# A change to a kernel

A Trainium2 kernel in Tile for eight cores. Each change is traced through the code before it is run; then its result is given, and at the end why.

## The inputs

From the reference program:

~~~python
kernel_name = 'mk_cond_resid_d4_seqx_r2_b9a6c9'
~~~

The reference program's inputs, by name, type and shape, before any split over the cores:

~~~text
x: bfloat16 [128, 128, 2048]
cond_128: bfloat16 [128, 128]
fside_S_0: bfloat16 [128]
L0_cond_weight: bfloat16 [128, 32, 9]
L0_cond_c_weight: bfloat16 [128, 128]
L1_cond_W0: bfloat16 [128, 128]
L1_cond_b0: bfloat16 [128]
L1_cond_W1: bfloat16 [128, 128]
L1_cond_b1: bfloat16 [128]
L1_cond_W2: bfloat16 [128, 8]
L1_cond_b2: bfloat16 [8]
L1_cond_weight: bfloat16 [8, 128, 128, 1]
L1_cond_bias_k: bfloat16 [8, 128]
L2_cond_W0: bfloat16 [128, 128]
L2_cond_b0: bfloat16 [128]
L2_cond_W1: bfloat16 [128, 128]
L2_cond_b1: bfloat16 [128]
L2_cond_W2: bfloat16 [128, 8]
L2_cond_b2: bfloat16 [8]
L2_cond_weight: bfloat16 [8, 128, 128, 1]
L2_cond_bias_k: bfloat16 [8, 128]
L3_cond_weight: bfloat16 [128, 32, 9]
L3_cond_c_weight: bfloat16 [128, 128]
~~~

## The kernel

This version passes the check below.

~~~python
import ml_dtypes
import numpy as np
from concourse import bass, mybir
from concourse.libnrt import ArmIdentity, get_dma_mask_from_physical
NB = 18
NSLOT = 2
NARMS = 128
L = 2048
BF = mybir.dt.bfloat16
F32 = mybir.dt.float32
ACTF = mybir.ActivationFunctionType
ALU = mybir.AluOpType
ET = mybir.EngineType
def input_shard_spec():
    return {}
def _routes():
    arms = [ArmIdentity(k, n=NARMS) for k in range(NARMS)]
    phys = {a.logical: a for a in arms}
    return arms, phys
def kernel(tc, ins, outs):
    nc = tc.nc
    out = outs[0]
    x = ins["x"]
    ident_np = np.eye(128, dtype=np.float32).astype(ml_dtypes.bfloat16)
    ident_dram = nc.inline_tensor(ident_np, name="ident_const")
    from contextlib import ExitStack
    es = ExitStack()
    with es:
        pool = es.enter_context(tc.tile_pool(name="keep", bufs=1))
        work = es.enter_context(tc.tile_pool(name="work", bufs=2))
        pbig = es.enter_context(tc.tile_pool(name="pbig", bufs=6, space=bass.MemoryType.PSUM))
        psml = es.enter_context(tc.tile_pool(name="psml", bufs=2, space=bass.MemoryType.PSUM))
        pid = nc.partition_id()
        rbuf = pool.tile([128, NSLOT, 7, L], BF, name="rbuf")
        o_t = [pool.tile([128, L], BF, name=f"o{i}") for i in range(NB)]
        T_t = [pool.tile([128, 4, L + 8], BF, name=f"T{i}") for i in range(2)]
        P_t = [pool.tile([128, 4, 514], BF, name=f"P{i}") for i in range(2)]
        def bsel(r):
            return pid * 2 + r if r < 2 else pid * 16 + (r - 2)
        def load_x(r):
            T = T_t[r % 2]
            src = x[bass.ds(bsel(r), 1), :, :].rearrange("o (g c) l -> c (o g) l", g=4)
            for k in range(4):
                nc.sync.dma_start(out=T[k * 32 : (k + 1) * 32, :, 4 - k : 4 - k + L], in_=src)
        ident = pool.tile([128, 128], BF, name="ident")
        nc.scalar.dma_start(out=ident[:], in_=ident_dram[:])
        cond = pool.tile([NB, 128], BF, name="cond")
        nc.sync.dma_start(out=cond[0:2, :], in_=ins["cond_128"][bass.ds(pid * 2, 2), :])
        nc.sync.dma_start(out=cond[2:NB, :], in_=ins["cond_128"][bass.ds(pid * 16, 16), :])
        W0, W1, W2, b0, b1, b2r, wk, bk = {}, {}, {}, {}, {}, {}, {}, {}
        for i, ln in ((0, "L1"), (1, "L2")):
            W0[i] = pool.tile([128, 128], BF, name=f"W0_{i}")
            nc.scalar.dma_start(out=W0[i][:], in_=ins[f"{ln}_cond_W0"][:, :])
            W1[i] = pool.tile([128, 128], BF, name=f"W1_{i}")
            nc.scalar.dma_start(out=W1[i][:], in_=ins[f"{ln}_cond_W1"][:, :])
            W2[i] = pool.tile([128, 8], BF, name=f"W2_{i}")
            nc.scalar.dma_start(out=W2[i][:], in_=ins[f"{ln}_cond_W2"][:, :])
            b2r[i] = pool.tile([1, 8], BF, name=f"b2r_{i}")
            nc.scalar.dma_start(out=b2r[i][:], in_=ins[f"{ln}_cond_b2"][:].unsqueeze(0))
            bk[i] = pool.tile([8, 128], BF, name=f"bk_{i}")
            nc.scalar.dma_start(out=bk[i][:], in_=ins[f"{ln}_cond_bias_k"][:, :])
        colb = pool.tile([128, 8], BF, name="colb")
        colf = pool.tile([128, 8], F32, name="colf")
        for j, nm in enumerate(["L1_cond_b0", "L2_cond_b0", "L1_cond_b1", "L2_cond_b1", "fside_S_0"]):
            nc.gpsimd.dma_start(out=colb[:, j : j + 1], in_=ins[nm][:].unsqueeze(1))
        nc.vector.tensor_copy(colf[:, 0:5], colb[:, 0:5])
        load_x(0)
        wn = {}
        cw = {}
        for i, ln in ((0, "L0"), (1, "L3")):
            wn[i] = pool.tile([128, 32, 9], BF, name=f"wn_{i}")
            nc.sync.dma_start(out=wn[i][:], in_=ins[f"{ln}_cond_weight"][:, :, :])
            cw[i] = pool.tile([128, 128], BF, name=f"cw_{i}")
            nc.sync.dma_start(out=cw[i][:], in_=ins[f"{ln}_cond_c_weight"][:, :])
        for i, ln in ((0, "L1"), (1, "L2")):
            wk[i] = pool.tile([128, 8, 128], BF, name=f"wk_{i}")
            nc.sync.dma_start(
                out=wk[i][:], in_=ins[f"{ln}_cond_weight"][:, :, :, :].rearrange("k o i u -> o k (i u)")
            )
        for T in T_t:
            nc.gpsimd.memset(T[:, :, 0:4], 0.0)
            nc.gpsimd.memset(T[:, :, L : L + 8], 0.0)
        for P in P_t:
            nc.gpsimd.memset(P[:, :, 0:1], 0.0)
            nc.gpsimd.memset(P[:, :, 513:514], 0.0)
        def ps_small(shape, dt, name):
            return psml.tile(shape, dt, name=name, tag="psml")
        S = pool.tile([128, 4, 32], BF, name="S")
        for g in range(4):
            q = slice(32 * g, 32 * g + 32)
            nc.vector.tensor_copy(S[q, :, :], ident[q, q].unsqueeze(1).broadcast_to([32, 4, 32]))
        G = pool.tile([128, 4], F32, name="G")
        nc.vector.memset(G[:], 0.0)
        for g in range(4):
            nc.vector.memset(G[32 * g : 32 * g + 32, g : g + 1], 1.0)
        ones = pool.tile([NB, 128], F32, name="ones")
        nc.vector.memset(ones[:], 1.0)
        onesb = pool.tile([1, NB], BF, name="onesb")
        nc.vector.memset(onesb[:], 1.0)
        pt = ps_small([128, NB], BF, "pt")
        nc.tensor.transpose(pt[:], cond[:], ident[0:NB, 0:NB])
        condT = pool.tile([128, NB], BF, name="condT")
        nc.vector.tensor_copy(condT[:], pt[:])
        ph = ps_small([128, 2, NB], F32, "ph")
        for i in (0, 1):
            nc.tensor.matmul(ph[:, i, :], lhsT=W0[i][:], rhs=condT[:], start=True, stop=True)
        h1 = pool.tile([128, 2, NB], BF, name="h1")
        for i in (0, 1):
            nc.scalar.activation(h1[:, i, :], ph[:, i, :], ACTF.Gelu, bias=colf[:, i : i + 1])
        ph2 = ps_small([128, 2, NB], F32, "ph2")
        for i in (0, 1):
            nc.tensor.matmul(ph2[:, i, :], lhsT=W1[i][:], rhs=h1[:, i, :], start=True, stop=True)
        h2 = pool.tile([128, 2, NB], BF, name="h2")
        for i in (0, 1):
            nc.scalar.activation(h2[:, i, :], ph2[:, i, :], ACTF.Gelu, bias=colf[:, 2 + i : 3 + i])
        pl = ps_small([NB, 2, 8], F32, "pl")
        for i in (0, 1):
            nc.tensor.matmul(pl[:, i, :], lhsT=h2[:, i, :], rhs=W2[i][:], start=True, stop=False)
            nc.tensor.matmul(pl[:, i, :], lhsT=onesb[:], rhs=b2r[i][:], start=False, stop=True)
        nmax = pool.tile([NB, 2], F32, name="nmax")
        nc.vector.tensor_reduce(nmax[:], pl[:], axis=mybir.AxisListType.X, op=ALU.max, negate=True)
        ex = pool.tile([NB, 2, 8], F32, name="ex")
        sm = pool.tile([NB, 2], F32, name="sm")
        for i in (0, 1):
            nc.scalar.activation(
                ex[:, i, :], pl[:, i, :], ACTF.Exp, bias=nmax[:, i : i + 1], accum_out=sm[:, i : i + 1]
            )
        rs = pool.tile([NB, 2], F32, name="rs")
        nc.vector.reciprocal(rs[:], sm[:])
        att = pool.tile([NB, 2, 8], F32, name="att")
        attb = pool.tile([NB, 2, 8], BF, name="attb")
        for i in (0, 1):
            nc.vector.tensor_scalar(att[:, i, :], ex[:, i, :], rs[:, i : i + 1], None, op0=ALU.mult)
        nc.vector.tensor_copy(attb[:], att[:])
        D = pool.tile([NB, 2, NB, 8], F32, name="D")
        for i in (0, 1):
            nc.vector.tensor_tensor(
                D[:, i, :, :],
                att[:, i, :].unsqueeze(1).broadcast_to([NB, NB, 8]),
                ident[0:NB, 0:NB].unsqueeze(2).broadcast_to([NB, NB, 8]),
                op=ALU.mult,
            )
        pa = ps_small([128, 2 * NB * 8], F32, "pa")
        nc.tensor.matmul(pa[:], lhsT=ones[:], rhs=D[:].rearrange("p a b c -> p (a b c)"), start=True, stop=True)
        abc = pool.tile([128, 2, NB, 8], F32, name="abc")
        nc.vector.tensor_copy(abc[:].rearrange("p a b c -> p (a b c)"), pa[:])
        pT = ps_small([8, 2, NB], BF, "pT")
        for i in (0, 1):
            nc.tensor.transpose(pT[:, i, :], attb[:, i, :], ident[0:NB, 0:NB])
        attT = pool.tile([8, 2, NB], BF, name="attT")
        nc.vector.tensor_copy(attT[:], pT[:])
        pb = ps_small([128, 2, NB], F32, "pb")
        for i in (0, 1):
            nc.tensor.matmul(pb[:, i, :], lhsT=bk[i][:], rhs=attT[:, i, :], start=True, stop=True)
        b1v = pool.tile([128, NB], BF, name="b1v")
        nc.vector.tensor_copy(b1v[:], pb[:, 0, :])
        b2v = pool.tile([128, NB], F32, name="b2v")
        nc.vector.tensor_copy(b2v[:], pb[:, 1, :])
        Wt = [pool.tile([128, 3, 128], BF, name="Wt0"), pool.tile([128, 12, 128], BF, name="Wt3")]
        for i, t0s in ((0, [0, 4, 8]), (1, list(range(-3, 9)))):
            wp = pool.tile([128, 16, 32], BF, name=f"wp_{i}")
            nc.gpsimd.memset(wp[:, 0:3, :], 0.0)
            nc.gpsimd.memset(wp[:, 12:16, :], 0.0)
            nc.gpsimd.tensor_copy(wp[:, 3:12, :], wn[i][:].rearrange("p c t -> p t c"))
            for a in range(0, len(t0s), 4):
                n = min(4, len(t0s) - a)
                pw = ps_small([128, n, 128], BF, "pw")
                for b in range(n):
                    t0 = t0s[a + b] + 3
                    nc.tensor.transpose(
                        pw[:, b, :], wp[:, t0 : t0 + 4, :].rearrange("p t c -> p (t c)"), ident[:]
                    )
                nc.vector.tensor_copy(Wt[i][:, a : a + n, :], pw[:])
        I4 = S[0:32, :, :].rearrange("p a b -> p (a b)")
        nc.vector.tensor_tensor(Wt[0][0:32, 1, :], Wt[0][0:32, 1, :], I4, op=ALU.add)
        for jp in range(4):
            q = slice(32 * jp, 32 * jp + 32)
            v = Wt[1][q, 4 - jp + 3, :]
            nc.vector.tensor_tensor(v, v, S[q, :, :].rearrange("p a b -> p (a b)"), op=ALU.add)
        pc = ps_small([128, 2, 128], BF, "pc")
        for i in (0, 1):
            nc.tensor.transpose(pc[:, i, :], cw[i][:], ident[:])
        cwT = pool.tile([128, 2, 128], BF, name="cwT")
        nc.vector.tensor_copy(cwT[:], pc[:])
        pbb = ps_small([128, 2, NB], F32, "pbb")
        for i in (0, 1):
            nc.tensor.matmul(pbb[:, i, :], lhsT=cwT[:, i, :], rhs=condT[:], start=True, stop=True)
        bias = pool.tile([128, 2, NB], F32, name="bias")
        nc.vector.tensor_scalar(bias[:], pbb[:], colf[:, 4:5], None, op0=ALU.add)
        w2T = pool.tile([128, 8, 128], BF, name="w2T")
        for a in (0, 4):
            pw = ps_small([128, 4, 128], BF, "pw2")
            for b in range(4):
                nc.tensor.transpose(pw[:, b, :], wk[1][:, a + b, :], ident[:])
            nc.vector.tensor_copy(w2T[:, a : a + 4, :], pw[:])
        def mm4(o, lhsT, rhs):
            for g in range(4):
                q = slice(32 * g, 32 * g + 32)
                nc.tensor.matmul(o[q], lhsT=lhsT[:, q], rhs=rhs, start=True, stop=True)
        def mix_mats(r):
            mats = []
            for i, w in ((0, wk[0]), (1, w2T)):
                acc = work.tile([128, 128], F32, name=f"acc{i}")
                m = work.tile([128, 128], BF, name=f"m{i}")
                for k in range(8):
                    nc.vector.scalar_tensor_tensor(
                        m[:] if k == 7 else acc[:],
                        w[:, k, :],
                        abc[:, i, r, k : k + 1],
                        ident[:] if k == 0 else acc[:],
                        op0=ALU.mult,
                        op1=ALU.add,
                    )
                mats.append(m)
            pm = ps_small([128, 128 + 8], F32, "pm")
            mm4(pm[:, 0:128], mats[0], mats[1][:])
            mm4(pm[:, 128:129], mats[1], b1v[:, r : r + 1])
            MT = work.tile([128, 128], BF, name="MT")
            nc.scalar.copy(MT[:], pm[:, 0:128])
            t = work.tile([128, 1], F32, name="t")
            nc.vector.tensor_tensor(t[:], pm[:, 128:129], b2v[:, r : r + 1], op=ALU.add)
            r4 = work.tile([128, 4], BF, name="r4")
            nc.vector.tensor_scalar(r4[:], G[:], t[:], None, op0=ALU.mult)
            p4 = ps_small([128, 4], F32, "p4")
            mm4(p4[:], S[:].rearrange("p a b -> p (a b)"), r4[:])
            bm = work.tile([128, 4], F32, name="bm")
            nc.vector.tensor_copy(bm[:], p4[:])
            return MT, bm
        def evac(eng, o, i, b):
            if eng == "A":
                nc.scalar.activation(o, i, ACTF.Identity, bias=b)
            else:
                nc.vector.tensor_scalar(o, i, b, None, op0=ALU.add)
        def pbig_tile(name):
            return pbig.tile([128, 512], F32, name=name, tag="pbig")
        def conv0(r):
            T = T_t[r % 2]
            y = work.tile([128, 4, 512], BF, name="y")
            for c in range(4):
                ps = pbig_tile("ps0")
                for q in range(3):
                    for g in range(4):
                        nc.tensor.matmul(
                            ps[32 * g : 32 * g + 32, :],
                            lhsT=Wt[0][:, q, 32 * g : 32 * g + 32],
                            rhs=T[:, g, c * 512 + 4 * q : c * 512 + 4 * q + 512],
                            start=q == 0,
                            stop=q == 2,
                        )
                evac(
                    "AADA"[c],
                    y[:, :, c * 128 : (c + 1) * 128].rearrange("p j m -> p m j"),
                    ps[:].rearrange("p (m j) -> p m j", j=4),
                    bias[:, 0, r : r + 1],
                )
            return y
        def mix(r, y, MT, bm):
            P = P_t[r % 2]
            for g in range(4):
                ps = pbig_tile("ps1")
                for j in range(4):
                    nc.tensor.matmul(
                        ps[32 * j : 32 * j + 32, :],
                        lhsT=MT[:, 32 * g : 32 * g + 32],
                        rhs=y[:, j, :],
                        start=True,
                        stop=True,
                    )
                evac("ADAA"[g], P[:, g, 1:513], ps[:], bm[:, g : g + 1])
        def conv3(r):
            P = P_t[r % 2]
            ov = o_t[r][:].rearrange("p (m j) -> p m j", j=4)
            for jp in range(4):
                ps = pbig_tile("ps3")
                for s in range(3):
                    t0 = 4 * (s - 1) - jp + 4 + 3
                    for g in range(4):
                        nc.tensor.matmul(
                            ps[32 * g : 32 * g + 32, :],
                            lhsT=Wt[1][:, t0, 32 * g : 32 * g + 32],
                            rhs=P[:, g, s : s + 512],
                            start=s == 0,
                            stop=s == 2,
                        )
                evac("ADAA"[jp], ov[:, :, jp], ps[:], bias[:, 1, r : r + 1])
        def batches(lo, hi):
            for r in range(lo, hi):
                if r + 1 < hi:
                    load_x(r + 1)
                MT, bm = mix_mats(r)
                y = conv0(r)
                if r > lo:
                    conv3(r - 1)
                mix(r, y, MT, bm)
            conv3(hi - 1)
        arms, phys = _routes()
        with tc.collective(replica_groups=[list(range(8))], shared_outs=[rbuf[:]], sems=2 * NSLOT) as cc:
            recv, credit = cc.sems[:NSLOT], cc.sems[NSLOT:]
            batches(0, 2)
            with tc.If(pid > 0):
                load_x(2)
                batches(2, NB)
            for arm in tc.SwitchCoreId(engines=[ET.Pool, ET.SP], n=NARMS):
                rank = arm.logical % 8
                base = arm.logical - rank
                root = phys[base]
                if rank != 0:
                    mask = get_dma_mask_from_physical(int(arm), int(root))
                    for r in range(NB):
                        s = r % NSLOT
                        if r >= NSLOT:
                            cc.wait_inc(credit[s], 1, block_collective=True)
                        cc.remote_dma(
                            rbuf[:, s, rank - 1, :],
                            o_t[r][:],
                            remote_sem=recv[s],
                            pid=root.pa.pnc,
                            routing_id=root.pa.rid,
                            dma_engine_mask=mask,
                        )
                else:
                    peers = [phys[base + p] for p in range(1, 8)]
                    tot = sum(bin(get_dma_mask_from_physical(int(q), int(arm))).count("1") for q in peers)
                    for r in range(2):
                        nc.sync.dma_start(out=out[r, :, :], in_=o_t[r][:])
                    for r in range(NB):
                        s = r % NSLOT
                        cc.wait_inc(recv[s], tot, acquire=[rbuf[:, s, :, :]])
                        for p in range(1, 8):
                            b = 2 * p + r if r < 2 else 16 * p + r - 2
                            nc.sync.dma_start(out=out[b, :, :], in_=rbuf[:, s, p - 1, :])
                        if r + NSLOT < NB:
                            for q in peers:
                                m = get_dma_mask_from_physical(int(arm), int(q))
                                cc.remote_sem_update(
                                    credit[s],
                                    pid=q.pa.pnc,
                                    routing_id=q.pa.rid,
                                    dma_engine_mask=m & -m,
                                    release=[rbuf[:, s, :, :]],
                                )
~~~

## The check

Each version is built for the chip and then run in the instruction-level simulator with its race detector on. The run must end, and the outputs must be finite and agree with the reference within bounds. A version can fail by a data race, a semaphore race, a deadlock, NaN or inf, wrong values, a read of memory that it has not written, or a refusal by the build. The simulator fills memory that was never written with NaN and refuses most reads of bytes that still belong to an earlier tile. Tile gives a tile its slot at its first write; tiles of one tag take their slots in the order in which the code first writes them, while other ready work may be reordered; a deadlock over slots is found when the kernel is built. The race detector takes semaphore waits and drains, with what follows from them, as order. Queue order serves between TensorE's matmuls and transposes, except in the row-tile case below; on another engine it does not order a compute instruction's write after an earlier compute instruction's read, whatever the distance. It also counts as data races, when nothing orders them, two engines on one PSUM bank and 32-partition quadrant, reads included; two matmuls from different row tiles of one tiling mode into one bank and quadrant; and two Pool instructions in which different Q7 cores both read or both write the same 16 partitions, the cores being counted from each operand's start partition. A wait on an engine's compute instruction covers its earlier compute instructions. Most reads of SBUF or PSUM bytes last written under another tensor's name are refused, padding included.

## Change 1, to the kernel above

~~~diff
--- before.py
+++ after.py
@@ -1,90 +1,95 @@
-import ml_dtypes
-import numpy as np
+from contextlib import ExitStack
 from concourse import bass, mybir
 from concourse.libnrt import ArmIdentity, get_dma_mask_from_physical
+from concourse.masks import make_identity
 NB = 18
-NSLOT = 2
+NSLOT = 4
+NRING = 9
 NARMS = 128
 L = 2048
+H = L // 4
 BF = mybir.dt.bfloat16
 F32 = mybir.dt.float32
 ACTF = mybir.ActivationFunctionType
 ALU = mybir.AluOpType
+AX = mybir.AxisListType
 ET = mybir.EngineType
 def input_shard_spec():
     return {}
 def _routes():
     arms = [ArmIdentity(k, n=NARMS) for k in range(NARMS)]
-    phys = {a.logical: a for a in arms}
-    return arms, phys
+    return {a.logical: a for a in arms}
 def kernel(tc, ins, outs):
     nc = tc.nc
     out = outs[0]
     x = ins["x"]
-    ident_np = np.eye(128, dtype=np.float32).astype(ml_dtypes.bfloat16)
-    ident_dram = nc.inline_tensor(ident_np, name="ident_const")
-    from contextlib import ExitStack
-    es = ExitStack()
-    with es:
+    with ExitStack() as es:
         pool = es.enter_context(tc.tile_pool(name="keep", bufs=1))
         work = es.enter_context(tc.tile_pool(name="work", bufs=2))
+        xpool = es.enter_context(tc.tile_pool(name="xp", bufs=2))
         pbig = es.enter_context(tc.tile_pool(name="pbig", bufs=6, space=bass.MemoryType.PSUM))
         psml = es.enter_context(tc.tile_pool(name="psml", bufs=2, space=bass.MemoryType.PSUM))
-        pid = nc.partition_id()
-        rbuf = pool.tile([128, NSLOT, 7, L], BF, name="rbuf")
-        o_t = [pool.tile([128, L], BF, name=f"o{i}") for i in range(NB)]
-        T_t = [pool.tile([128, 4, L + 8], BF, name=f"T{i}") for i in range(2)]
-        P_t = [pool.tile([128, 4, 514], BF, name=f"P{i}") for i in range(2)]
-        def bsel(r):
-            return pid * 2 + r if r < 2 else pid * 16 + (r - 2)
-        def load_x(r):
-            T = T_t[r % 2]
-            src = x[bass.ds(bsel(r), 1), :, :].rearrange("o (g c) l -> c (o g) l", g=4)
-            for k in range(4):
-                nc.sync.dma_start(out=T[k * 32 : (k + 1) * 32, :, 4 - k : 4 - k + L], in_=src)
-        ident = pool.tile([128, 128], BF, name="ident")
-        nc.scalar.dma_start(out=ident[:], in_=ident_dram[:])
-        cond = pool.tile([NB, 128], BF, name="cond")
-        nc.sync.dma_start(out=cond[0:2, :], in_=ins["cond_128"][bass.ds(pid * 2, 2), :])
-        nc.sync.dma_start(out=cond[2:NB, :], in_=ins["cond_128"][bass.ds(pid * 16, 16), :])
-        W0, W1, W2, b0, b1, b2r, wk, bk = {}, {}, {}, {}, {}, {}, {}, {}
+        def ps_small(shape, dt, name):
+            return psml.tile(shape, dt, name=name, tag="psml")
+        pid_sp = nc.sync.partition_id()
+        cond = pool.tile([128, 128], BF, name="cond")
+        nc.scalar.dma_start(out=cond[:], in_=ins["cond_128"][:, :])
+        W0, W1 = {}, {}
         for i, ln in ((0, "L1"), (1, "L2")):
             W0[i] = pool.tile([128, 128], BF, name=f"W0_{i}")
             nc.scalar.dma_start(out=W0[i][:], in_=ins[f"{ln}_cond_W0"][:, :])
+        for i, ln in ((0, "L1"), (1, "L2")):
             W1[i] = pool.tile([128, 128], BF, name=f"W1_{i}")
             nc.scalar.dma_start(out=W1[i][:], in_=ins[f"{ln}_cond_W1"][:, :])
-            W2[i] = pool.tile([128, 8], BF, name=f"W2_{i}")
-            nc.scalar.dma_start(out=W2[i][:], in_=ins[f"{ln}_cond_W2"][:, :])
-            b2r[i] = pool.tile([1, 8], BF, name=f"b2r_{i}")
-            nc.scalar.dma_start(out=b2r[i][:], in_=ins[f"{ln}_cond_b2"][:].unsqueeze(0))
-            bk[i] = pool.tile([8, 128], BF, name=f"bk_{i}")
-            nc.scalar.dma_start(out=bk[i][:], in_=ins[f"{ln}_cond_bias_k"][:, :])
-        colb = pool.tile([128, 8], BF, name="colb")
-        colf = pool.tile([128, 8], F32, name="colf")
-        for j, nm in enumerate(["L1_cond_b0", "L2_cond_b0", "L1_cond_b1", "L2_cond_b1", "fside_S_0"]):
-            nc.gpsimd.dma_start(out=colb[:, j : j + 1], in_=ins[nm][:].unsqueeze(1))
-        nc.vector.tensor_copy(colf[:, 0:5], colb[:, 0:5])
-        load_x(0)
-        wn = {}
-        cw = {}
+        xn = {}
+        def load_x(r, p):
+            b = p * 2 + r if r < 2 else p * 16 + (r - 2)
+            xn[r] = xpool.tile([128, L], BF, name="xn")
+            nc.sync.dma_start(out=xn[r][:], in_=x[bass.ds(b, 1), :, :].rearrange("o c l -> (o c) l"))
+        load_x(0, pid_sp)
+        wn, cw, wk = {}, {}, {}
         for i, ln in ((0, "L0"), (1, "L3")):
             wn[i] = pool.tile([128, 32, 9], BF, name=f"wn_{i}")
-            nc.sync.dma_start(out=wn[i][:], in_=ins[f"{ln}_cond_weight"][:, :, :])
             cw[i] = pool.tile([128, 128], BF, name=f"cw_{i}")
-            nc.sync.dma_start(out=cw[i][:], in_=ins[f"{ln}_cond_c_weight"][:, :])
+        for i in (0, 1):
+            wk[i] = pool.tile([128, 8, 129], BF, name=f"wk_{i}")
+        wsrc = [ins[f"{ln}_cond_weight"][:, :, :, :].rearrange("k o i u -> o k (i u)") for ln in ("L1", "L2")]
+        nc.sync.dma_start(out=wn[0][:], in_=ins["L0_cond_weight"][:, :, :])
+        nc.sync.dma_start(out=wk[0][:, :, 0:128], in_=wsrc[0])
+        nc.sync.dma_start(out=cw[0][:], in_=ins["L0_cond_c_weight"][:, :])
+        nc.sync.dma_start(out=wk[1][:, :, 0:128], in_=wsrc[1])
+        load_x(1, pid_sp)
+        nc.sync.dma_start(out=wn[1][:], in_=ins["L3_cond_weight"][:, :, :])
+        nc.sync.dma_start(out=cw[1][:], in_=ins["L3_cond_c_weight"][:, :])
+        ident = pool.tile([128, 129], BF, name="ident")
+        nc.gpsimd.memset(ident[:, 128:129], 0.0)
+        make_identity(nc, ident[:, 0:128])
+        ident_sq = ident[:, 0:128]
+        brow = pool.tile([1, 5, 128], BF, name="brow")
+        for j, nm in enumerate(["L1_cond_b0", "L2_cond_b0", "L1_cond_b1", "L2_cond_b1"]):
+            nc.gpsimd.dma_start(out=brow[:, j, :], in_=ins[nm][:].unsqueeze(0))
+        W2 = pool.tile([128, 2, 8], BF, name="W2")
+        b2row = pool.tile([1, 2, 8], BF, name="b2row")
+        bk = pool.tile([8, 2, 128], BF, name="bk")
         for i, ln in ((0, "L1"), (1, "L2")):
-            wk[i] = pool.tile([128, 8, 128], BF, name=f"wk_{i}")
-            nc.sync.dma_start(
-                out=wk[i][:], in_=ins[f"{ln}_cond_weight"][:, :, :, :].rearrange("k o i u -> o k (i u)")
-            )
-        for T in T_t:
-            nc.gpsimd.memset(T[:, :, 0:4], 0.0)
-            nc.gpsimd.memset(T[:, :, L : L + 8], 0.0)
-        for P in P_t:
+            nc.gpsimd.dma_start(out=W2[:, i, :], in_=ins[f"{ln}_cond_W2"][:, :])
+        for i, ln in ((0, "L1"), (1, "L2")):
+            nc.gpsimd.dma_start(out=b2row[:, i, :], in_=ins[f"{ln}_cond_b2"][:].unsqueeze(0))
+        nc.gpsimd.dma_start(out=brow[:, 4, :], in_=ins["fside_S_0"][:].unsqueeze(0))
+        for i, ln in ((0, "L1"), (1, "L2")):
+            nc.gpsimd.dma_start(out=bk[:, i, :], in_=ins[f"{ln}_cond_bias_k"][:, :])
+        onesb = pool.tile([1, 128], BF, name="onesb")
+        nc.vector.memset(onesb[:], 1.0)
+        warm = pool.tile([1, 8], F32, name="warm")
+        nc.scalar.activation(warm[:], onesb[:, 0:8], ACTF.Gelu)
+        pid = nc.partition_id()
+        rbuf = pool.tile([128, NSLOT, 7, L], BF, name="rbuf")
+        o_ring = [pool.tile([128, L], BF, name=f"o{i}") for i in range(NRING)]
+        X_t = [pool.tile([128, 4, 514], BF, name=f"X{i}") for i in range(2)]
+        P_t = [pool.tile([128, 4, 514], BF, name=f"P{i}") for i in range(2)]
+        for P in X_t + P_t:
             nc.gpsimd.memset(P[:, :, 0:1], 0.0)
             nc.gpsimd.memset(P[:, :, 513:514], 0.0)
-        def ps_small(shape, dt, name):
-            return psml.tile(shape, dt, name=name, tag="psml")
         S = pool.tile([128, 4, 32], BF, name="S")
         for g in range(4):
             q = slice(32 * g, 32 * g + 32)
@@ -93,171 +98,217 @@
         nc.vector.memset(G[:], 0.0)
         for g in range(4):
             nc.vector.memset(G[32 * g : 32 * g + 32, g : g + 1], 1.0)
-        ones = pool.tile([NB, 128], F32, name="ones")
-        nc.vector.memset(ones[:], 1.0)
-        onesb = pool.tile([1, NB], BF, name="onesb")
-        nc.vector.memset(onesb[:], 1.0)
-        pt = ps_small([128, NB], BF, "pt")
-        nc.tensor.transpose(pt[:], cond[:], ident[0:NB, 0:NB])
+        pt = ps_small([128, 128], BF, "pt")
+        nc.tensor.transpose(pt[:], cond[:], ident_sq)
         condT = pool.tile([128, NB], BF, name="condT")
-        nc.vector.tensor_copy(condT[:], pt[:])
-        ph = ps_small([128, 2, NB], F32, "ph")
+        nc.vector.tensor_copy(condT[:, 0:2], pt[:, bass.ds(pid * 2, 2)])
+        nc.vector.tensor_copy(condT[:, 2:NB], pt[:, bass.ds(pid * 16, 16)])
+        def mlp(W, src, rows, name):
+            ph = ps_small([128, 2, NB], F32, "p" + name)
+            for i in (0, 1):
+                nc.tensor.matmul(ph[:, i, :], lhsT=W[i][:], rhs=src(i), start=True, stop=False)
+                nc.tensor.matmul(
+                    ph[:, i, :], lhsT=brow[:, rows + i, :], rhs=onesb[:, 0:NB], start=False, stop=True
+                )
+            h = pool.tile([128, 2, NB], BF, name=name)
+            nc.scalar.activation(h[:], ph[:], ACTF.Gelu)
+            return h
+        h1 = mlp(W0, lambda i: condT[:], 0, "h1")
+        h2 = mlp(W1, lambda i: h1[:, i, :], 2, "h2")
+        ex = pool.tile([128, 2, NB, 8], F32, name="ex")
+        rs = pool.tile([128, 2, NB], F32, name="rs")
+        def softmax(r0, n):
+            lg = ps_small([128, 2, n, 8], F32, "lg")
+            direct = n <= 2
+            for i in (0, 1):
+                for r in range(n):
+                    if direct:
+                        nc.tensor.matmul(
+                            lg[:, i, r, :], lhsT=onesb[:], rhs=b2row[:, i, :], start=True, stop=False
+                        )
+                    nc.tensor.matmul(
+                        lg[:, i, r, :],
+                        lhsT=h2[:, i, r0 + r : r0 + r + 1].broadcast_to([128, 128]),
+                        rhs=W2[:, i, :],
+                        start=not direct,
+                        stop=True,
+                    )
+            mx = pool.tile([128, 2, n], F32, name=f"mx{r0}")
+            d = pool.tile([128, 2, n, 8], F32, name=f"d{r0}", tag="d")
+            src = lg
+            if not direct:
+                pb2 = ps_small([128, 2, 8], F32, "pb2")
+                nc.tensor.matmul(pb2[:], lhsT=onesb[:], rhs=b2row[:], start=True, stop=True)
+                b2all = pool.tile([128, 2, 8], F32, name="b2all")
+                nc.vector.tensor_copy(b2all[:], pb2[:])
+                nc.vector.tensor_tensor(
+                    d[:], lg[:], b2all[:].unsqueeze(2).broadcast_to([128, 2, n, 8]), op=ALU.add
+                )
+                src = d
+            nc.vector.tensor_reduce(mx[:], src[:], axis=AX.X, op=ALU.max)
+            nc.vector.tensor_tensor(
+                d[:], src[:], mx[:].unsqueeze(3).broadcast_to([128, 2, n, 8]), op=ALU.subtract
+            )
+            t = pool.tile([128, 2, n, 8], F32, name=f"t{r0}", tag="t")
+            nc.scalar.activation(t[:], d[:], ACTF.Tanh, scale=0.5)
+            nc.vector.tensor_scalar(d[:], t[:], -1.0, 1.0, op0=ALU.mult, op1=ALU.add)
+            e = ex[:, :, r0 : r0 + n, :]
+            nc.vector.reciprocal(d[:], d[:])
+            nc.vector.scalar_tensor_tensor(e, t[:], 1.0, d[:], op0=ALU.add, op1=ALU.mult)
+            nc.vector.tensor_reduce(mx[:], e, axis=AX.X, op=ALU.add)
+            nc.vector.reciprocal(rs[:, :, r0 : r0 + n], mx[:])
+        softmax(0, 2)
+        Wt = [pool.tile([128, 12, 128], BF, name=f"Wt{i}") for i in (0, 1)]
+        def conv_weights(i, eng, evs):
+            wp = pool.tile([128, 16, 32], BF, name=f"wp_{i}", tag="wp")
+            nc.gpsimd.memset(wp[:, 0:3, :], 0.0)
+            nc.gpsimd.memset(wp[:, 12:16, :], 0.0)
+            eng.tensor_copy(wp[:, 3:12, :], wn[i][:].rearrange("p c t -> p t c"))
+            eng.tensor_tensor(wp[:, 7, :], wp[:, 7, :], S[:, 0, :], op=ALU.add)
+            for a in range(0, 12, 4):
+                pw = pbig.tile([128, 4, 128], BF, name="pw", tag="pbig")
+                for b in range(4):
+                    nc.tensor.transpose(
+                        pw[:, b, :],
+                        wp[:, a + b : a + b + 4, :].rearrange("p t c -> p (t c)"),
+                        ident_sq,
+                    )
+                if evs[a // 4] == "A":
+                    nc.scalar.copy(Wt[i][:, a : a + 4, :], pw[:])
+                else:
+                    nc.vector.tensor_copy(Wt[i][:, a : a + 4, :], pw[:])
+        conv_weights(0, nc.vector, "ADA")
+        bias = pool.tile([128, 2, NB], F32, name="bias")
+        def conv_bias(i):
+            pc = ps_small([128, 128], BF, "pc")
+            nc.tensor.transpose(pc[:], cw[i][:], ident_sq)
+            cwT = pool.tile([128, 128], BF, name=f"cwT{i}")
+            nc.vector.tensor_copy(cwT[:], pc[:])
+            pb = ps_small([128, NB], F32, "pb")
+            nc.tensor.matmul(pb[:], lhsT=cwT[:], rhs=condT[:], start=True, stop=False)
+            nc.tensor.matmul(pb[:], lhsT=brow[:, 4, :], rhs=onesb[:, 0:NB], start=False, stop=True)
+            nc.vector.tensor_copy(bias[:, i, :], pb[:])
+        conv_bias(0)
+        pk = ps_small([128, 2, 8], BF, "pk")
         for i in (0, 1):
-            nc.tensor.matmul(ph[:, i, :], lhsT=W0[i][:], rhs=condT[:], start=True, stop=True)
-        h1 = pool.tile([128, 2, NB], BF, name="h1")
-        for i in (0, 1):
-            nc.scalar.activation(h1[:, i, :], ph[:, i, :], ACTF.Gelu, bias=colf[:, i : i + 1])
-        ph2 = ps_small([128, 2, NB], F32, "ph2")
-        for i in (0, 1):
-            nc.tensor.matmul(ph2[:, i, :], lhsT=W1[i][:], rhs=h1[:, i, :], start=True, stop=True)
-        h2 = pool.tile([128, 2, NB], BF, name="h2")
-        for i in (0, 1):
-            nc.scalar.activation(h2[:, i, :], ph2[:, i, :], ACTF.Gelu, bias=colf[:, 2 + i : 3 + i])
-        pl = ps_small([NB, 2, 8], F32, "pl")
-        for i in (0, 1):
-            nc.tensor.matmul(pl[:, i, :], lhsT=h2[:, i, :], rhs=W2[i][:], start=True, stop=False)
-            nc.tensor.matmul(pl[:, i, :], lhsT=onesb[:], rhs=b2r[i][:], start=False, stop=True)
-        nmax = pool.tile([NB, 2], F32, name="nmax")
-        nc.vector.tensor_reduce(nmax[:], pl[:], axis=mybir.AxisListType.X, op=ALU.max, negate=True)
-        ex = pool.tile([NB, 2, 8], F32, name="ex")
-        sm = pool.tile([NB, 2], F32, name="sm")
-        for i in (0, 1):
-            nc.scalar.activation(
-                ex[:, i, :], pl[:, i, :], ACTF.Exp, bias=nmax[:, i : i + 1], accum_out=sm[:, i : i + 1]
+            nc.tensor.transpose(pk[:, i, :], bk[:, i, :], ident[0:8, 0:8])
+        nc.vector.tensor_copy(wk[0][:, :, 128], pk[:, 0, :])
+        bk2 = pool.tile([128, 8], F32, name="bk2")
+        nc.vector.tensor_copy(bk2[:], pk[:, 1, :])
+        b2rep = pool.tile([128, 4, NB], F32, name="b2rep")
+        def mix_bias(r0, n):
+            rr = slice(r0, r0 + n)
+            pr = pool.tile([128, n, 8], F32, name=f"pr{r0}", tag="t")
+            nc.vector.tensor_tensor(
+                pr[:], ex[:, 1, rr, :], bk2[:].unsqueeze(1).broadcast_to([128, n, 8]), op=ALU.mult
             )
-        rs = pool.tile([NB, 2], F32, name="rs")
-        nc.vector.reciprocal(rs[:], sm[:])
-        att = pool.tile([NB, 2, 8], F32, name="att")
-        attb = pool.tile([NB, 2, 8], BF, name="attb")
-        for i in (0, 1):
-            nc.vector.tensor_scalar(att[:, i, :], ex[:, i, :], rs[:, i : i + 1], None, op0=ALU.mult)
-        nc.vector.tensor_copy(attb[:], att[:])
-        D = pool.tile([NB, 2, NB, 8], F32, name="D")
-        for i in (0, 1):
+            bv = pool.tile([128, n], F32, name=f"bv{r0}")
+            nc.vector.tensor_reduce(bv[:], pr[:], axis=AX.X, op=ALU.add)
+            nc.vector.tensor_tensor(bv[:], bv[:], rs[:, 1, rr], op=ALU.mult)
+            gb = pool.tile([128, 4, n], BF, name=f"gb{r0}")
             nc.vector.tensor_tensor(
-                D[:, i, :, :],
-                att[:, i, :].unsqueeze(1).broadcast_to([NB, NB, 8]),
-                ident[0:NB, 0:NB].unsqueeze(2).broadcast_to([NB, NB, 8]),
+                gb[:],
+                G[:].unsqueeze(2).broadcast_to([128, 4, n]),
+                bv[:].unsqueeze(1).broadcast_to([128, 4, n]),
                 op=ALU.mult,
             )
-        pa = ps_small([128, 2 * NB * 8], F32, "pa")
-        nc.tensor.matmul(pa[:], lhsT=ones[:], rhs=D[:].rearrange("p a b c -> p (a b c)"), start=True, stop=True)
-        abc = pool.tile([128, 2, NB, 8], F32, name="abc")
-        nc.vector.tensor_copy(abc[:].rearrange("p a b c -> p (a b c)"), pa[:])
-        pT = ps_small([8, 2, NB], BF, "pT")
-        for i in (0, 1):
-            nc.tensor.transpose(pT[:, i, :], attb[:, i, :], ident[0:NB, 0:NB])
-        attT = pool.tile([8, 2, NB], BF, name="attT")
-        nc.vector.tensor_copy(attT[:], pT[:])
-        pb = ps_small([128, 2, NB], F32, "pb")
-        for i in (0, 1):
-            nc.tensor.matmul(pb[:, i, :], lhsT=bk[i][:], rhs=attT[:, i, :], start=True, stop=True)
-        b1v = pool.tile([128, NB], BF, name="b1v")
-        nc.vector.tensor_copy(b1v[:], pb[:, 0, :])
-        b2v = pool.tile([128, NB], F32, name="b2v")
-        nc.vector.tensor_copy(b2v[:], pb[:, 1, :])
-        Wt = [pool.tile([128, 3, 128], BF, name="Wt0"), pool.tile([128, 12, 128], BF, name="Wt3")]
-        for i, t0s in ((0, [0, 4, 8]), (1, list(range(-3, 9)))):
-            wp = pool.tile([128, 16, 32], BF, name=f"wp_{i}")
-            nc.gpsimd.memset(wp[:, 0:3, :], 0.0)
-            nc.gpsimd.memset(wp[:, 12:16, :], 0.0)
-            nc.gpsimd.tensor_copy(wp[:, 3:12, :], wn[i][:].rearrange("p c t -> p t c"))
-            for a in range(0, len(t0s), 4):
-                n = min(4, len(t0s) - a)
-                pw = ps_small([128, n, 128], BF, "pw")
-                for b in range(n):
-                    t0 = t0s[a + b] + 3
-                    nc.tensor.transpose(
-                        pw[:, b, :], wp[:, t0 : t0 + 4, :].rearrange("p t c -> p (t c)"), ident[:]
-                    )
-                nc.vector.tensor_copy(Wt[i][:, a : a + n, :], pw[:])
-        I4 = S[0:32, :, :].rearrange("p a b -> p (a b)")
-        nc.vector.tensor_tensor(Wt[0][0:32, 1, :], Wt[0][0:32, 1, :], I4, op=ALU.add)
-        for jp in range(4):
-            q = slice(32 * jp, 32 * jp + 32)
-            v = Wt[1][q, 4 - jp + 3, :]
-            nc.vector.tensor_tensor(v, v, S[q, :, :].rearrange("p a b -> p (a b)"), op=ALU.add)
-        pc = ps_small([128, 2, 128], BF, "pc")
-        for i in (0, 1):
-            nc.tensor.transpose(pc[:, i, :], cw[i][:], ident[:])
-        cwT = pool.tile([128, 2, 128], BF, name="cwT")
-        nc.vector.tensor_copy(cwT[:], pc[:])
-        pbb = ps_small([128, 2, NB], F32, "pbb")
-        for i in (0, 1):
-            nc.tensor.matmul(pbb[:, i, :], lhsT=cwT[:, i, :], rhs=condT[:], start=True, stop=True)
-        bias = pool.tile([128, 2, NB], F32, name="bias")
-        nc.vector.tensor_scalar(bias[:], pbb[:], colf[:, 4:5], None, op0=ALU.add)
-        w2T = pool.tile([128, 8, 128], BF, name="w2T")
-        for a in (0, 4):
-            pw = ps_small([128, 4, 128], BF, "pw2")
-            for b in range(4):
-                nc.tensor.transpose(pw[:, b, :], wk[1][:, a + b, :], ident[:])
-            nc.vector.tensor_copy(w2T[:, a : a + 4, :], pw[:])
-        def mm4(o, lhsT, rhs):
+            p4 = ps_small([128, 4, n], F32, "p4")
+            nc.tensor.matmul(p4[:], lhsT=S[:].rearrange("p a b -> p (a b)"), rhs=gb[:], start=True, stop=True)
+            nc.vector.tensor_copy(b2rep[:, :, rr], p4[:])
+        def mix_mats(r):
+            dg = pool.tile([128, 2, 8, 128], BF, name="dg", tag="dg")
+            pa = ps_small([128, 272], F32, "pa")
+            for i in (0, 1):
+                for k in range(8):
+                    nc.vector.tensor_scalar(
+                        dg[:, i, k, :], ident_sq, ex[:, i, r, k : k + 1], None, op0=ALU.mult
+                    )
+                for k in range(8):
+                    if i == 0:
+                        nc.tensor.matmul(
+                            pa[:, 0:129], lhsT=dg[:, 0, k, :], rhs=wk[0][:, k, :], start=k == 0, stop=k == 7
+                        )
+                    else:
+                        nc.tensor.matmul(
+                            pa[:, 132:260],
+                            lhsT=wk[1][:, k, 0:128],
+                            rhs=dg[:, 1, k, :],
+                            start=k == 0,
+                            stop=k == 7,
+                        )
+            m0 = work.tile([128, 129], BF, name="m0")
+            m1 = work.tile([128, 128], BF, name="m1")
+            nc.vector.scalar_tensor_tensor(
+                m0[:], pa[:, 0:129], rs[:, 0, r : r + 1], ident[:], op0=ALU.mult, op1=ALU.add
+            )
+            nc.vector.scalar_tensor_tensor(
+                m1[:], pa[:, 132:260], rs[:, 1, r : r + 1], ident_sq, op0=ALU.mult, op1=ALU.add
+            )
+            pm = ps_small([128, 132], F32, "pm")
+            nc.tensor.matmul(pm[:, 0:128], lhsT=m0[:, 0:128], rhs=m1[:], start=True, stop=True)
             for g in range(4):
-                q = slice(32 * g, 32 * g + 32)
-                nc.tensor.matmul(o[q], lhsT=lhsT[:, q], rhs=rhs, start=True, stop=True)
-        def mix_mats(r):
-            mats = []
-            for i, w in ((0, wk[0]), (1, w2T)):
-                acc = work.tile([128, 128], F32, name=f"acc{i}")
-                m = work.tile([128, 128], BF, name=f"m{i}")
-                for k in range(8):
-                    nc.vector.scalar_tensor_tensor(
-                        m[:] if k == 7 else acc[:],
-                        w[:, k, :],
-                        abc[:, i, r, k : k + 1],
-                        ident[:] if k == 0 else acc[:],
-                        op0=ALU.mult,
-                        op1=ALU.add,
-                    )
-                mats.append(m)
-            pm = ps_small([128, 128 + 8], F32, "pm")
-            mm4(pm[:, 0:128], mats[0], mats[1][:])
-            mm4(pm[:, 128:129], mats[1], b1v[:, r : r + 1])
+                for j in range(4):
+                    nc.tensor.matmul(
+                        pm[32 * j : 32 * j + 32, 128 + g : 129 + g],
+                        lhsT=m1[:, 32 * g : 32 * g + 32],
+                        rhs=m0[:, 128:129],
+                        start=True,
+                        stop=True,
+                    )
             MT = work.tile([128, 128], BF, name="MT")
             nc.scalar.copy(MT[:], pm[:, 0:128])
-            t = work.tile([128, 1], F32, name="t")
-            nc.vector.tensor_tensor(t[:], pm[:, 128:129], b2v[:, r : r + 1], op=ALU.add)
-            r4 = work.tile([128, 4], BF, name="r4")
-            nc.vector.tensor_scalar(r4[:], G[:], t[:], None, op0=ALU.mult)
-            p4 = ps_small([128, 4], F32, "p4")
-            mm4(p4[:], S[:].rearrange("p a b -> p (a b)"), r4[:])
             bm = work.tile([128, 4], F32, name="bm")
-            nc.vector.tensor_copy(bm[:], p4[:])
+            nc.vector.tensor_tensor(bm[:], pm[:, 128:132], b2rep[:, :, r], op=ALU.add)
             return MT, bm
         def evac(eng, o, i, b):
             if eng == "A":
-                nc.scalar.activation(o, i, ACTF.Identity, bias=b)
+                if b is None:
+                    nc.scalar.copy(o, i)
+                else:
+                    nc.scalar.activation(o, i, ACTF.Identity, bias=b)
+            elif b is None:
+                nc.vector.tensor_copy(o, i)
             else:
                 nc.vector.tensor_scalar(o, i, b, None, op0=ALU.add)
         def pbig_tile(name):
-            return pbig.tile([128, 512], F32, name=name, tag="pbig")
-        def conv0(r):
-            T = T_t[r % 2]
-            y = work.tile([128, 4, 512], BF, name="y")
-            for c in range(4):
-                ps = pbig_tile("ps0")
-                for q in range(3):
+            return pbig.tile([128, H], F32, name=name, tag="pbig")
+        def poly(r):
+            X = X_t[r % 2]
+            xv = xn[r][:].rearrange("p (m j) -> p j m", j=4)
+            for g in range(4):
+                ps = pbig_tile("psx")
+                for j in range(4):
+                    nc.tensor.matmul(
+                        ps[32 * j : 32 * j + 32, :],
+                        lhsT=ident[:, 32 * g : 32 * g + 32],
+                        rhs=xv[:, j, :],
+                        start=True,
+                        stop=True,
+                    )
+                evac("ADAD"[g], X[:, g, 1:513], ps[:], None)
+        def conv(i, src, dst, b, engs):
+            for jp in range(4):
+                ps = pbig_tile("psc")
+                for s in range(3):
                     for g in range(4):
                         nc.tensor.matmul(
                             ps[32 * g : 32 * g + 32, :],
-                            lhsT=Wt[0][:, q, 32 * g : 32 * g + 32],
-                            rhs=T[:, g, c * 512 + 4 * q : c * 512 + 4 * q + 512],
-                            start=q == 0,
-                            stop=q == 2,
+                            lhsT=Wt[i][:, 4 * s - jp + 3, 32 * g : 32 * g + 32],
+                            rhs=src[:, g, s : s + H],
+                            start=s == 0,
+                            stop=s == 2,
                         )
-                evac(
-                    "AADA"[c],
-                    y[:, :, c * 128 : (c + 1) * 128].rearrange("p j m -> p m j"),
-                    ps[:].rearrange("p (m j) -> p m j", j=4),
-                    bias[:, 0, r : r + 1],
-                )
-            return y
-        def mix(r, y, MT, bm):
-            P = P_t[r % 2]
+                evac(engs[jp], dst(jp), ps[:], b)
+        ys, mats = {}, {}
+        def conv0(r):
+            y = work.tile([128, 4, H], BF, name="y")
+            ys[r] = y
+            conv(0, X_t[r % 2], lambda jp: y[:, jp, :], bias[:, 0, r : r + 1], "ADAA")
+        def mix(r):
+            P, y = P_t[r % 2], ys.pop(r)
+            MT, bm = mats.pop(r)
             for g in range(4):
-                ps = pbig_tile("ps1")
+                ps = pbig_tile("psm")
                 for j in range(4):
                     nc.tensor.matmul(
                         ps[32 * j : 32 * j + 32, :],
@@ -266,64 +317,64 @@
                         start=True,
                         stop=True,
                     )
-                evac("ADAA"[g], P[:, g, 1:513], ps[:], bm[:, g : g + 1])
+                evac("ADAD"[g], P[:, g, 1:513], ps[:], bm[:, g : g + 1])
         def conv3(r):
-            P = P_t[r % 2]
-            ov = o_t[r][:].rearrange("p (m j) -> p m j", j=4)
-            for jp in range(4):
-                ps = pbig_tile("ps3")
-                for s in range(3):
-                    t0 = 4 * (s - 1) - jp + 4 + 3
-                    for g in range(4):
-                        nc.tensor.matmul(
-                            ps[32 * g : 32 * g + 32, :],
-                            lhsT=Wt[1][:, t0, 32 * g : 32 * g + 32],
-                            rhs=P[:, g, s : s + 512],
-                            start=s == 0,
-                            stop=s == 2,
-                        )
-                evac("ADAA"[jp], ov[:, :, jp], ps[:], bias[:, 1, r : r + 1])
-        def batches(lo, hi):
+            ov = o_ring[r % NRING][:].rearrange("p (m j) -> p m j", j=4)
+            conv(1, P_t[r % 2], lambda jp: ov[:, :, jp], bias[:, 1, r : r + 1], "ADAA")
+        def segment(lo, hi, first=None):
+            if first is None:
+                for r in range(lo, min(lo + 2, hi)):
+                    load_x(r, pid)
+            poly(lo)
+            conv0(lo)
+            mats[lo] = mix_mats(lo)
+            if lo + 1 < hi:
+                poly(lo + 1)
+            if first:
+                first()
             for r in range(lo, hi):
+                mix(r)
                 if r + 1 < hi:
-                    load_x(r + 1)
-                MT, bm = mix_mats(r)
-                y = conv0(r)
-                if r > lo:
-                    conv3(r - 1)
-                mix(r, y, MT, bm)
-            conv3(hi - 1)
-        arms, phys = _routes()
+                    conv0(r + 1)
+                    mats[r + 1] = mix_mats(r + 1)
+                if r + 2 < hi:
+                    load_x(r + 2, pid)
+                    poly(r + 2)
+                conv3(r)
+        def rest():
+            conv_weights(1, nc.gpsimd, "DAD")
+            conv_bias(1)
+            softmax(2, NB - 2)
+            mix_bias(2, NB - 2)
+        phys = _routes()
         with tc.collective(replica_groups=[list(range(8))], shared_outs=[rbuf[:]], sems=2 * NSLOT) as cc:
             recv, credit = cc.sems[:NSLOT], cc.sems[NSLOT:]
-            batches(0, 2)
-            with tc.If(pid > 0):
-                load_x(2)
-                batches(2, NB)
-            for arm in tc.SwitchCoreId(engines=[ET.Pool, ET.SP], n=NARMS):
-                rank = arm.logical % 8
-                base = arm.logical - rank
-                root = phys[base]
-                if rank != 0:
-                    mask = get_dma_mask_from_physical(int(arm), int(root))
-                    for r in range(NB):
-                        s = r % NSLOT
-                        if r >= NSLOT:
-                            cc.wait_inc(credit[s], 1, block_collective=True)
-                        cc.remote_dma(
-                            rbuf[:, s, rank - 1, :],
-                            o_t[r][:],
-                            remote_sem=recv[s],
-                            pid=root.pa.pnc,
-                            routing_id=root.pa.rid,
-                            dma_engine_mask=mask,
-                        )
-                else:
+            def exchange(lo, hi):
+                for arm in tc.SwitchCoreId(engines=[ET.Pool, ET.SP], n=NARMS):
+                    rank = arm.logical % 8
+                    base = arm.logical - rank
+                    root = phys[base]
+                    if rank != 0:
+                        mask = get_dma_mask_from_physical(int(arm), int(root))
+                        for r in range(lo, hi):
+                            s = r % NSLOT
+                            if r >= NSLOT:
+                                cc.wait_inc(credit[s], 1, block_collective=True)
+                            cc.remote_dma(
+                                rbuf[:, s, rank - 1, :],
+                                o_ring[r % NRING][:],
+                                remote_sem=recv[s],
+                                pid=root.pa.pnc,
+                                routing_id=root.pa.rid,
+                                dma_engine_mask=mask,
+                            )
+                        continue
                     peers = [phys[base + p] for p in range(1, 8)]
                     tot = sum(bin(get_dma_mask_from_physical(int(q), int(arm))).count("1") for q in peers)
-                    for r in range(2):
-                        nc.sync.dma_start(out=out[r, :, :], in_=o_t[r][:])
-                    for r in range(NB):
+                    if lo == 0:
+                        for r in range(2):
+                            nc.sync.dma_start(out=out[r, :, :], in_=o_ring[r][:])
+                    for r in range(lo, hi):
                         s = r % NSLOT
                         cc.wait_inc(recv[s], tot, acquire=[rbuf[:, s, :, :]])
                         for p in range(1, 8):
@@ -339,3 +390,11 @@
                                     dma_engine_mask=m & -m,
                                     release=[rbuf[:, s, :, :]],
                                 )
+            mix_bias(0, 2)
+            segment(0, 2, first=rest)
+            with tc.If(pid > 0):
+                segment(2, NRING)
+            exchange(0, NRING)
+            with tc.If(pid > 0):
+                segment(NRING, NB)
+            exchange(NRING, NB)
~~~

### Trace

1. The diff in order.
   - Header: `NSLOT` 2→4, `NRING = 9`, `make_identity`.
   - Loads: `xn` tiles (xpool, 2 slots) replace `T_t`; `cond` [128,128]; `wk` widened to 129; `ident` 129 wide; `brow`, `W2`, `b2row`, `bk` as rows.
   - `o_ring` of 9 replaces 18 `o_t`; `X_t` is added.
   - Prologue: `mlp`, `softmax` by tanh, `conv_weights`, `conv_bias`, `mix_bias`; tags `d`, `t`, `wp`, `dg` with one slot each.
   - `mix_mats` by matmul into `pa`; `poly`, a common `conv`, `segment`.
   - `exchange(lo, hi)` runs twice with a compute `If` between; 8 semaphores.

2. SBUF space, bytes per partition, each tile rounded up to 32.
   - `rbuf` 4·7·2048·2 = 114688; `o_ring` 36864 → 151552.
   - `X_t`, `P_t` 4·4128 → 168064; `xn` 8192, `y` 8192 → 184448.
   - `wk` 4160, `wn` 1152, `cw` 512, `Wt` 6144 → 196416.
   - `wp` 1024, `dg` 4096, `ex` 1152, `d` 1024, `t` 1024 → 204736.
   - `b2rep` 288, `W0`/`W1` 1024, `cond` 256, `ident` 288, `S` 256, `brow` 1280, `bk` 512 → 208640.
   - `m0` 576, `m1` 512, `MT` 512, `bm` 64, `cwT` 512, `onesb` 256 → 211072.
   - Small tiles (`condT`, `h1`, `h2`, `W2`, `b2row`, `warm`, `rs`, `bias`, `b2all`, `bk2`, `mx`, `bv`, `gb`, `G`) 1216 → 212288.
   The Trainium skill's SBUF page gives 224−16 KiB = 212992 as usable. About 700 bytes remain, so the visible tiles fit. Any builder constants are not printed.

3. PSUM: six `pbig` and two `psml` slots, eight banks. Largest `psml` tile: `pa`, 272·4 = 1088 bytes; `lg` with n=16 takes 1024. Could two slots deadlock? `softmax(2,16)` holds `lg` and `pb2`; both are freed by the copy and the add. `pa` and `pm` overlap only until `m0` and `m1` are written. No third tile is needed while two are held.

4. One-slot tags. `t`: first writes go t0, pr0, t2, pr2; each predecessor's last reader stands before the next first write in the code. `d`: d0, d2. `wp`: wp_0 is last read by its transposes. `dg`: its matmuls end before the next `mix_mats`. No slot cycle is formed.

5. Accumulation bits. In `softmax(0,2)` each of four groups in one bank does bias `start=True`, then W2 with `start=not direct`, which is False. Another group's start would clear the bits of an open group, but groups are issued one after another and matmuls write in issue order. In `pa` the group for i=0 closes at k=7 before i=1 starts; the clear leaves data. K=1 beside K=128 matmuls are not two row tiles of one tiling mode. In `mlp` the pair likewise closes before the next starts.

6. Softmax algebra: t = tanh(d/2), d := 1−t, e = (1+t)/(1−t) = exp(d). With d ≤ 0 the denominator lies in [1, 2), so no division by zero arises. `mx` is reused for the sum after its last use as maximum; `rs` is the reciprocal. `ex` rows 0–1 are written before batches 0 and 1, rows 2–17 in `rest`.

7. Is `wk[0][:, :, 128]` written before read? `tensor_copy(wk[0][:, :, 128], pk[:, 0, :])` stands before the first `mix_mats`; `wk[1]`'s column 128 is never read because only `0:128` is used. `ident[:, 128:129]` is memset to 0, so `m0[:,128]` becomes the mixed bias. `make_identity` fills the rest; its body is not printed.

8. Matrices. For i=0, diagonal times `wk0` gives e·wk0; for i=1, `lhsT=wk[1]` with diagonal gives the transpose scaled by column, which is the old `w2T`. `MT` = m0ᵀm1 as before. The bias column writes pm[32j+c, 128+g] = t[32g+c], exactly the old S·r4 result. `b2rep` adds the second bias by the same replication. Each DVE operation takes one PSUM tensor at most. ACT and DVE both read `pm`; the bank is one tile, and same-bank pairs of engines are serialised.

9. Conv. `poly` gives X[32j+c, g, 1+m] = x[32g+c, 4m+j]. `conv` uses tap index 4s−jp+3: from 0 (s=0, jp=3) to 11 (s=2, jp=0); the old conv3's 4(s−1)−jp+7 is equal. `Wt` has 12 entries from transposes of `wp[a+b : a+b+4]`, last 11..15 inside 16. The residual goes into `wp[:, 7]`, the centre tap 4, where S[:,0,:] is one at c = p mod 32. Source columns s..s+511 reach 513; edges are memset.

10. `condT` comes from `pt[:, ds(pid*2,2)]` and `ds(pid*16,16)`, ending at 128 for pid 7. Element-aligned bf16 PSUM reads are allowed. The broadcast stationary `h2` column has step 0, inside the step range that the Trainium skill states for Fast Weight Load.

11. Segments. `segment(0,2,first=rest)`: poly 0, conv0 0, mats 0, poly 1, rest (fills `Wt[1]`, `bias[:,1]`), then mix 0, conv0 1, mats 1, conv3 0, mix 1, conv3 1. Middle trip r=4 of (2,9): mix 4, conv0 5, mats 5, load 6, poly 6 into `X_t[0]` after conv0(4) read it, then conv3 4. Last r=17: mix and conv3 only. `xn` needs two slots; load 6 waits for poly 4.

12. Credits. First exchange, peer: r=0..3 free; r=4..8 wait on credits for slots 0,1,2,3,0. Root after r=0..8 releases r+4 = 4..12. Second exchange: peers take 9..12, root goes on to r=13, giving credits 14..17 from r=10..13 (13 from r=9). No wait lacks an increment. A second credit on slot 1 follows only after batch 5 arrived, which the peer sent after its first, so one wait cannot be met by another's increment.

13. Does conv3(9) overwrite `o_ring[0]` while a remote DMA reads it? Credits prove batches 0–4 landed; `o_ring[5..8]` are not proven by credits. `cc.remote_dma(..., o_ring[r % NRING][:], ...)` names the tile as its source, and Tile tracks write-after-read on tile accesses and makes the semaphores. How the local read end is signalled is not printed, so no fault follows from the lines. On the root, `out` DMAs read `o_ring[0..1]`, and pid 0 skips later segments.

14. Weighing: the shapes, slots, bits and credits close. The riskiest new access is conv3(14..17) writing `o_ring[5..8]` after the first exchange, closed by Tile's dependency on the source tile; next is the 700-byte SBUF margin. The forecast is that the version passes.

Verdict before the run: it passes the check (chance of passing: 64 in 100).

### Result

The version passed the check.

## Why change 1 passed

A near version read memory that it had not written, or went out of bounds:

~~~text
concourse.bass_interp.WorkerFailure: Worker process crashed during simulation: 1 (exit code 1), 2 (exit code 1), 3 (exit code 1), 4 (exit code 1), 5 (exit code 1), 6 (exit code 1), 7 (exit code 1), 8 (exit code 1)
Worker 1 raised RuntimeError: Attempt to read data for sbuf tensor b2rep_283 (id: 56) accessed memory that's uninitialized
(The other workers' errors are in this exception's `raised`, and on stderr.)
~~~

From that version to this one:

~~~diff
--- before.py
+++ after.py
@@ -344,5 +344,4 @@
         def rest():
             conv_weights(1, nc.gpsimd, "DAD")
-            mix_bias(0, 2)
             conv_bias(1)
             softmax(2, NB - 2)
@@ -392,4 +391,5 @@
                                     release=[rbuf[:, s, :, :]],
                                 )
+            mix_bias(0, 2)
             segment(0, 2, first=rest)
             with tc.If(pid > 0):
~~~

The change splits the mixing bias. `mix_bias` fills `b2rep`, and `mix_mats` now ends with `nc.vector.tensor_tensor(bm[:], pm[:, 128:132], b2rep[:, :, r], op=ALU.add)`. `segment` calls `mats[lo] = mix_mats(lo)` before `first()`, so for batch 0 column 0 of `b2rep` is read, in the order of the code, before anything in `rest`.

The line that keeps this right is `mix_bias(0, 2)` directly before `segment(0, 2, first=rest)`. Its inputs are ready there: `bk2` is copied just after `conv_bias(0)`, and `softmax(0, 2)` has filled columns 0 and 1 of `ex` and `rs`. The remaining 16 columns come from `mix_bias(2, NB - 2)` in `rest`, ahead of their first reader, `mix_mats(2)`.

The near version differs only in having that call inside `rest`. Its read of column 0 then precedes the write in the code, and the simulator stopped with `b2rep_283` "uninitialized". That the reader is the `bm` addition is certain from the printed code, the only place that reads `b2rep`. Tile orders accesses to the same bytes as the code writes them; it cannot move a later write ahead of an earlier read of those bytes. The rule that unwritten memory may as a rule not be read is the check's.

The simulator pass does not settle whether the remote sends' source reads are ordered on a chip.

The trace in hindsight. The forecast was right, but no step tested the placement that decides the case. Step 11 lists "mats 0, poly 1, rest" and says `rest` fills `Wt[1]` and `bias[:,1]`, without asking who writes `b2rep` column 0 before mats 0; step 8 uses `b2rep` without its order.

Step 3, "`pa` and `pm` overlap": false, since `pm`'s first matmul reads `m0` and `m1`, whose writes are the last reads of `pa`.

Step 8, "exactly the old S·r4 result": false; the old `t` already held `b2v`, while the new `pm` columns lack it until `b2rep` is added.

Step 1, "`brow`, `W2`, `b2row`, `bk` as rows": false for two of the four, since `W2` is [128, 2, 8] and `bk` is [8, 2, 128]; only `brow` and `b2row` lie on one partition. Nothing later rests on it.

The byte total of 212288 recounts, leaving a few hundred bytes. The build settles that doubt. Step 13 rested on unprinted signalling; the run reported no race there.

To carry over. When a prologue is split and part of it is deferred into a callback, list every reader that runs before the callback and check that each column it reads is filled by a call placed earlier.
